# A change to a kernel

A Trainium2 kernel in raw Bass. Each change is traced through the code before it is run; then its result is given, and at the end why.

## The inputs

From the reference program:

~~~python
kernel_name = 'mk_flamingo_gated_d1_seqx_r4_9b02d5'
~~~

The reference program's inputs, by name, type and shape:

~~~text
x: float32 [1, 2048, 256]
ctx_1024: float32 [1, 1601, 256]
g_xattn: float32 [1]
g_ffn: float32 [1]
L0_xattn_ln_l_w: float32 [256]
L0_xattn_ln_l_b: float32 [256]
L0_xattn_ln_c_w: float32 [256]
L0_xattn_ln_c_b: float32 [256]
L0_xattn_Wq: float32 [256, 1024]
L0_xattn_Wkv: float32 [256, 2048]
L0_xattn_Wo: float32 [1024, 256]
L0_xattn_bo: float32 [256]
L0_ffn_w_gate: float32 [768, 256]
L0_ffn_w_up: float32 [768, 256]
L0_ffn_w_down: float32 [256, 768]
~~~

## The kernel

This version passes the check below. Parts that the changes do not touch are left out, as marked.

~~~python
from contextlib import ExitStack
import concourse.bass as bass
from concourse import mybir
ALU = mybir.AluOpType
ACT = mybir.ActivationFunctionType
AX_X = mybir.AxisListType.X
F32 = mybir.dt.float32
F32R = mybir.dt.float32r
I16 = mybir.dt.int16
I32 = mybir.dt.int32
U16T = mybir.dt.uint16
P = 128
N, S, DM = 2048, 1601, 256
H, DH = 16, 64
FF = 768
QB = 32
KT = DM // P
PAIRS = H // 2
NB = 512
NBS = N // NB
NT = N // P
ST = -(-S // P)
SLAST = S - (ST - 1) * P
FULL = S // P
HALF = P // 2
KEYS = FULL * P + HALF
CTXW = KEYS + HALF + 1
# ... lines 28 to 38 stand in the diff
CLIP = 11.0
EXP_LO, EXP_HI = 1.6701700790245659e-05, 59874.14171519782
MAGIC = 12582912.0
QMAX = 32767.0
ROOT_MAGIC = 1597463007.0
# ... lines 44 to 46 left out
FT = FF // P
WBLK = FF // QB
# ... lines 49 to 55 left out
def steps_of(t):
    return FULL + (t + 1) % 2
def tiles_to(t, st=0):
    return (2 * FULL + 1) * (t // 2) + (FULL + 1) * (t % 2) + st
def sums_to(t, n=0):
    return FULL * t + n
def sums_after(t, st):
    if t % 2 == 0:
        return sums_to(t, max(st, 1)) if st < FULL else sums_to(t + 1, 2)
    return sums_to(t, 1 if st < 2 else st + 1)
def tile_at(g):
    pair, st = divmod(g, 2 * FULL + 1)
    return (2 * pair, st) if st <= FULL else (2 * pair + 1, st - FULL - 1)
class Seg:
    def __init__(self, t0):
        self.t0 = t0
    def count(self, per_segment, c):
        return per_segment * self.t0 + c
    def next(self):
        return Seg(self.t0 + 1)
# ... lines 76 to 79 left out
def first_of(p):
    return ORDER.index((p, 0))
def last_of(p):
    return ORDER.index((p, NBS - 1))
def kv_blocks(t):
    if t < SEGS - 2 * NBS:
        return [(t // NBS + 1, t % NBS)] if t else [(1, 0)]
    return {WT0 - 3: [(PAIRS - 1, 0)], WT0 - 2: [(PAIRS - 1, 1)], WT0 - 1: [(PAIRS - 1, 2), (PAIRS - 1, 3)]}.get(t, [])
def turn_of(t):
    return next((i for i, segs in enumerate(DENS) if t in segs), None)
def turn_in(t):
    return next((i for i, segs in enumerate(DENS) if segs[-1] == t - 1), None)
def rows_turned(i):
    return sum(2 * len(segs) for segs in DENS[:i])
def y_segments(t):
    early = [t - 4] if 4 <= t <= WT0 + 2 else []
    return early + ([t - 2] if t > WT0 else [])
def scaled_in(t):
    if t == WT0:
        return [t - 3, t - 2]
    return [t - 3] if 3 <= t < WT0 else []
def segment_jobs(t):
    if t == 0:
        jobs = [(0, ("k", 0, 1)), (0, ("v", 0, 1)), (0, ("cT", 2, 0)), (0, ("cT", 2, 1)),
# ... lines 104 to 107 left out
        return jobs + [(8, ("kvl",)), (FULL, ("m", 1))]
    jobs = [(0, ("el",))] if t == 2 else []
    for p, b in kv_blocks(t):
        jobs += [(0, ("k", p, b)), (0, ("v", p, b))]
    if t + 1 < SEGS:
        jobs += [(0, ("q", t + 1))]
    for s in y_segments(t):
# ... lines 115 to 122 stand in the diff
def job_table():
    order = [("cT", 0, k) for k in range(KT)] + [("lT", 0, k) for k in range(KT)]
# ... lines 125 to 131 stand in the diff
    return JOBS[key] % 2
def place_of(key, seg):
    return JOBS[key] // 2
def attention_ffn(nc, x, ctx_rows, g_xattn, g_ffn, ln_l_w, ln_l_b, ln_c_w, ln_c_b,
                  Wq, Wkv, Wo, bo, w_gate, w_up, w_down, out):
# ... lines 137 to 139 left out
    with ExitStack() as ctx:
        def sb(name, shape, dt=F32, stack=ctx):
            return stack.enter_context(nc.sbuf_tensor(name, shape, dt))
        def sem(name):
            return ctx.enter_context(nc.semaphore(name))
        xacc = sb("xacc", [P, NT, DM])
        z = sb("z", [P, NT, DM])
        ident = sb("ident", [P, P])
        ones = sb("ones", [P, P])
        gates = sb("gates", [P, 2])
# ... lines 150 to 155 stand in the diff
        fst = sb("fst", [P, 5, 32])
        with ExitStack() as early:
            wkv_even = sb("wkv_even", [P, 2 * H * DH], stack=early)
        wdT = sb("wdT", [P, 2, FT, DM], F32R)
        with ExitStack() as early:
# ... lines 161 to 163 left out
        with ExitStack() as att:
# ... lines 165 to 168 left out
            e_buf = sb("e_buf", [P, E_BUFS, 2, NB], stack=att)
            acc = sb("acc", [P, 3, 2, NB], stack=att)
            rden = sb("rden", [P, 2, NB], stack=att)
            den_row = sb("den_row", [P, NB], stack=att)
            den_spread = sb("den_spread", [P, NB // QB], stack=att)
            inv_spread = sb("inv_spread", [P, NB // QB], stack=att)
            oT = sb("oT", [P, 5, NB], stack=att)
            wq_all = sb("wq_all", [P, KT, H * DH], stack=att)
            wl = sb("wl", [P, KT, QB], stack=att)
# ... lines 178 to 180 left out
            el_spread = sb("el_spread", [P, NB // QB], stack=att)
            el_cols = sb("el_cols", [P, 2, NBS], stack=att)
# ... lines 183 to 189 left out
            e_flat = e_buf[:, :, :, :].rearrange("p a b n -> p (a b n)")
            cblocks = [e_flat[:, 4 * 2 * NB:5 * 2 * NB], acc[:, 1, :, :].rearrange("p h n -> p (h n)"),
                       acc[:, 2, :, :].rearrange("p h n -> p (h n)"), e_flat[:, 5 * 2 * NB:5 * 2 * NB + DM]]
# ... lines 193 to 214 left out
        ps_s, ps_o, ps_m = ps[:, 0:4, :], ps[:, 4:6, :], ps[:, 6:8, :]
# ... lines 216 to 219 left out
        ident_zero, ident_done = sem("ident_zero"), sem("ident_done")
        dve_chain = sem("dve_chain")
        ctx_norm, lat_norm, lat_root, lat_pool = sem("ctx_norm"), sem("lat_norm"), sem("lat_root"), sem("lat_pool")
        w_inverse, w_scaled, w_round, w_quant = sem("w_inverse"), sem("w_scaled"), sem("w_round"), sem("w_quant")
# ... lines 224 to 227 left out
        ebc_landed, el_spread_landed, den_whole, o_fixed, o_part = sem("ebc_landed"), sem("el_spread_landed"), sem("den_whole"), sem("o_fixed"), sem("o_part")
        job_ready = [sem("job_ready0"), sem("job_ready1")]
        job_taken = [sem("job_taken0"), sem("job_taken1")]
        w_high = sem("w_high")
        scores_ready, exp_done, clip_done, pv_done = sem("scores_ready"), sem("exp_done"), sem("clip_done"), sem("pv_done")
        summed = sem("summed")
        o_half, o_out = sem("o_half"), sem("o_out")
        den_landed, inv_done, inv_stored, inv_landed = sem("den_landed"), sem("inv_done"), sem("inv_stored"), sem("inv_landed")
# ... lines 236 to 246 left out
        def await_job(eng, key, seg=None):
            eng.wait_ge(job_ready[bank_of(key)], place_of(key, seg) + 1)
        def await_taken(eng, key, seg=None):
            eng.wait_ge(job_taken[bank_of(key)], place_of(key, seg) + 1)
        def await_all_taken(eng, keys, seg=None):
            for bank in range(2):
                mine = [key for key in keys if bank_of(key) == bank]
                if mine:
                    await_taken(eng, max(mine, key=JOBS.get), seg)
# ... lines 256 to 276 left out
        def _(sp):
# ... lines 278 to 290 left out
            def load_pair(p, parity):
                for n, (w, at) in enumerate(((Wq, 0), (Wkv, 0), (Wkv, H * DH))):
                    sp.dma_start(wst[:, parity, n, :, :],
                                 w[:, bass.ds(P * p + at, P)].rearrange("(k q) n -> q k n", q=P)).then_inc(w_loaded[parity], 16)
# ... lines 295 to 306 left out
            def turn_last_key_weights():
                await_taken(sp, ("kvl",))
                for n in range(4):
                    sp.dma_start(kvl_rows[n:n + 1, :], el_one[QB * n:QB * n + 1, :]).then_inc(kvl_stored, 16)
# ... lines 311 to 315 left out
            def store_last_key():
                sp.wait_ge(el_clip, 1)
                for b in range(NBS):
                    sp.dma_start(el_rows[b, :, :], el_one[QB * b:QB * b + H, :]).then_inc(el_stored, 16)
                sp.wait_ge(el_stored, 16 * NBS)
                p, b = ORDER[SEGS - 1]
                for h in range(2):
                    sp.dma_start(el_cols[:, h, :], el_rows[b, 2 * p + h, :].rearrange("(q p) -> p q", p=P),
                                 allow_slow_non_contiguous=True).then_inc(el_cols_landed, 16)
            def load_last_key(t, j):
                p, b = ORDER[t]
                sp.wait_ge(wl_mult, KT)
                for h in range(2):
                    sp.dma_start(ebc[DH * h:DH * h + DH, j, :],
                                 el_rows[b, 2 * p + h:2 * p + h + 1, :].to_broadcast([DH, NB])).then_inc(ebc_landed, 16)
            def load_ffn_weights():
                await_taken(sp, ("lT", NBS - 1, 1))
# ... lines 333 to 337 left out
            def turn_denominator(i):
                segs = DENS[i]
                if i:
                    sp.wait_ge(inv_done, i)
                    sp.wait_ge(o_fixed, segs[0])
                for j, t in enumerate(segs):
                    p, b = ORDER[t]
                    load_last_key(t, j)
                    sp.dma_start(el_spread[2 * QB * j:2 * QB * j + 2 * QB, :],
                                 el_rows[b, 2 * p:2 * p + 2, :].rearrange("c (p e) -> (c p) e", p=QB)).then_inc(el_spread_landed, 16)
                if segs[-1] == SEGS - 2:
                    load_last_key(SEGS - 1, 1)
                await_taken(sp, ("den", segs[0]))
                rows = 2 * len(segs)
                for c in range(rows):
                    sp.dma_start(den_spread[QB * c:QB * c + QB, :],
                                 den_row[QB * c:QB * c + 1, :].rearrange("a (p e) -> a p e", p=QB)).then_inc(den_landed, 16)
                sp.wait_ge(inv_done, i + 1)
                sp.dma_start(inv_rows[0:rows, :].rearrange("c (p e) -> (c p) e", p=QB), inv_spread[0:QB * rows, :]).then_inc(inv_stored, 16)
# ... lines 357 to 361 left out
            def run(seg):
# ... lines 363 to 368 left out
                if seg.t0 % NBS == NBS - 1 and seg.t0 < SEGS - 2 * NBS:
                    p = (seg.t0 + 5) // NBS
                    await_taken(sp, ("q", seg.t0), seg)
                    sp.wait_ge(wo_scaled, p - 1)
                    load_pair(p, p % 2)
                if turn_in(seg.t0) is not None:
                    turn_denominator(turn_in(seg.t0))
# ... lines 376 to 383 left out
        def _(pool):
            pool.memset(ident[:, :], 0.0).then_inc(ident_zero, 1)
            pool.wait_ge(ident_zero, 1)
            pool.affine_select(out=ident[:, :], in_=ident[:, :], compare_op=ALU.not_equal, fill=1.0, base=0,
                               pattern=[[-1, P]], channel_multiplier=1).then_inc(ident_done, 1)
# ... lines 389 to 393 left out
            for t in range(4, NT):
                n = lat_at(t)
                pool.tensor_scalar(z[:, t, :], xacc[:, t, :], lnt[:, 1, n:n + 1], lnt[:, 3, n:n + 1],
                                   ALU.mult, ALU.add).then_inc(lat_pool, 1)
            pool.wait_ge(lat_norm, 4)
            pool.wait_ge(lat_pool, NT - 4)
            def run(seg):
                t0 = seg.t0
                p, b = ORDER[t0]
                if b == 0:
                    pool.wait_ge(w_loaded[p % 2], (p // 2 + 1) * 64)
                    if p >= 2:
                        await_job(pool, ("y", last_of(p - 2), 1), seg)
# ... lines 407 to 418 left out
        def _(act):
            act.wait_ge(in_small, 16 * 7)
            nc.scalar.activation(tg[:, :], gates[:, :], ACT.Tanh).then_inc(tanh_done, 1)
            def take_T(key, dst, n, w):
                k = key[2]
                await_job(act, key)
                nc.scalar.activation(dst[:, k, key[1] * NB:key[1] * NB + w], ps_m[:, bank_of(key), 0:w], ACT.Identity,
                                     bias=cols[:, n + 1, k:k + 1], scale=cols[:, n, k:k + 1]).then_inc(job_taken[bank_of(key)], 1)
            def q_take(seg, t):
                key = ("q", t)
                await_job(act, key, seg)
                nc.scalar.copy(qb[:, t % 2, :], ps_m[:, bank_of(key), :]).then_inc(job_taken[bank_of(key)], 1)
            def k_take(seg, p, b):
                key, w = ("k", p, b), cols_of(b)
                await_job(act, key, seg)
                nc.scalar.copy(kb[p % 2][:, b * NB:b * NB + w], ps_m[:, bank_of(key), 0:w]).then_inc(job_taken[bank_of(key)], 1)
            def v_take(seg, p, b):
                key = ("v", p, b)
                await_job(act, key, seg)
                if b < SB - 1:
                    nc.scalar.copy(vb[:, p % 2, 4 * b:4 * b + 4, :],
                                   ps_m[:, bank_of(key), :].rearrange("p (t n) -> p t n", n=P)).then_inc(job_taken[bank_of(key)], 1)
                else:
                    nc.scalar.copy(vb[:, p % 2, FULL, :], ps_m[:, bank_of(key), 0:P]).then_inc(job_taken[bank_of(key)], 1)
# ... lines 443 to 453 left out
            def w_take(m, j):
                key = ("wT", m, j)
                await_job(act, key)
                nc.scalar.copy(w_at(m, 0, j), ps_m[:, bank_of(key), :]).then_inc(w_high, 1)
            def den_take(seg, i):
                key = ("den", DENS[i][0])
                await_job(act, key, seg)
# ... lines 461 to 466 stand in the diff
                                     bias=lnt[:, 3, n:n + 1], scale=lnt[:, 1, n:n + 1]).then_inc(h_norm, 1)
            def half_out(seg, t):
                act.wait_ge(pv_done, tiles_to(t + 1))
                if t >= 5:
                    await_job(act, ("y", t - 5, 1), seg)
                nc.scalar.copy(oT[:, t % 5, :], ps_o[:, 0, :]).then_inc(o_half, 1)
            def shared_out(t):
                key = ("m", t)
                await_job(act, key)
                if t >= 5:
                    await_job(act, ("y", t - 5, 1))
                nc.scalar.copy(oT[:, t % 5, :], ps_m[:, bank_of(key), :]).then_inc(job_taken[bank_of(key)], 1)
            def kvl_take():
                key = ("kvl",)
                await_job(act, key)
                nc.scalar.copy(el_one[:, :], ps_m[:, bank_of(key), :]).then_inc(job_taken[bank_of(key)], 1)
            def el_take():
                key = ("el",)
                await_job(act, key)
                act.wait_ge(kvl_stored, 64)
                nc.scalar.activation(el_one[:, :], ps_m[:, bank_of(key), :], ACT.Exp,
                                     scale=float(DH) ** -0.5).then_inc(job_taken[bank_of(key)], 1)
            def run(seg):
                t0 = seg.t0
                for st in range(steps_of(t0)):
                    g = tiles_to(t0, st)
                    act.wait_ge(scores_ready, g + 1)
                    if g >= E_BUFS:
                        act.wait_ge(pv_done, g + 1 - E_BUFS)
                        act.wait_ge(summed, sums_after(*tile_at(g - E_BUFS)))
                    nc.scalar.activation(e_buf[:, g % E_BUFS, :, :], sc[:, g % 2, :, :], ACT.Exp,
# ... lines 498 to 520 left out
                    if st == 2:
                        if t0 == 2:
                            el_take()
                        for p, b in kv_blocks(t0):
                            k_take(seg, p, b)
                            v_take(seg, p, b)
                        if t0 + 1 < SEGS:
# ... lines 528 to 540 stand in the diff
                            h_normalise(n)
            segments(act, run)
            act.wait_ge(h_root, 3)
            for n in range(NT - NBS, NT - NBS + 2):
                h_normalise(n)
            nc.scalar.activation(warm[:, :], ones[:, 0:1], ACT.Sigmoid)
            act.wait_ge(scale_done, 1)
            for j in range(KT * NBS):
# ... lines 549 to 553 left out
                nc.scalar.copy(hT[:, 0, k, b * NB:(b + 1) * NB], h_piece(j)).then_inc(h_high, 1)
            half = FT * NBS
            def f1_take(c):
                m, f, b = f1_place(c)
                act.wait_ge(f1_ready, c + 1)
                nc.scalar.copy((gt, up)[m][:, f, b * NB:(b + 1) * NB], ps[:, c % 7, :]).then_inc(f1_out, 1)
# ... lines 560 to 580 left out
            for m in range(2):
                act.wait_ge(oi_done, m + 1)
                nc.scalar.copy(ohl[:, 0, 0, :, P * m:P * m + P], oi[:, 0, :, P * m:P * m + P]).then_inc(o_high, 1)
            for g in range(1, GROUPS):
# ... lines 585 to 587 left out
                nc.scalar.copy(ohl[:, g % 2, 0, :, :], oi[:, g % 2, :, :]).then_inc(o_high, 1)
        @block.vector
        def _(dve):
            chain = [0]
            def link(ins):
                chain[0] += 1
                ins.then_inc(dve_chain, 1)
                dve.wait_ge(dve_chain, chain[0])
            def moments(at, src, ready=None):
                for n, a in enumerate(src):
                    if ready and n in ready:
                        dve.wait_ge(ready[n], 16)
# ... lines 600 to 615 left out
            def normalise(at, src, dst, done):
                for n, (a, b) in enumerate(zip(src, dst)):
                    r = a.shape[0]
                    dve.tensor_scalar(b, a, mv[0:r, at + n, 0:1], lnt[0:r, 1, at + n:at + n + 1],
                                      ALU.subtract, ALU.mult).then_inc(done, 1)
            def top(dst, src):
                return dve.tensor_reduce(dst, src, AX_X, ALU.max, apply_absolute_value=True)
            def root_step(first, end, k):
                dve.wait_ge(dve_chain, chain[0])
                a, y, u, m = (lnt[:, j, first:end] for j in range(4))
                if k == 0:
                    ins = dve.tensor_scalar(a, mv[:, first:end, 1], 1.0, EPS, ALU.mult, ALU.add)
                elif k == 1:
                    ins = dve.tensor_scalar(y.bitcast(I32), a.bitcast(I32), 1, None, ALU.logical_shift_right)
                elif k == 2:
                    ins = dve.tensor_scalar(y.bitcast(I32), y.bitcast(I32), -1.0, ROOT_MAGIC, ALU.mult, ALU.add)
                elif k == 3 + 3 * NEWTON:
# ... lines 633 to 635 left out
                elif k % 3 == 0:
                    ins = dve.tensor_tensor(u, y, y, ALU.mult)
                elif k % 3 == 1:
                    ins = dve.scalar_tensor_tensor(out=u, in0=u, scalar=-0.5, in1=a, op0=ALU.mult, op1=ALU.mult)
                else:
                    ins = dve.scalar_tensor_tensor(out=y, in0=u, scalar=1.5, in1=y, op0=ALU.add, op1=ALU.mult)
# ... lines 642 to 649 left out
            def norm_piece(t0, st, place):
                if (t0, st, place) in ((SEGS - 3, 4, 1), (SEGS - 2, 4, 1), (SEGS - 1, 3, 1)):
                    b = t0 - (SEGS - 3)
                    for half in range(2):
                        await_taken(dve, ("y", t0 - 2, half))
                    moments(LN3 + 4 * b, rows_of_block(b))
                k = 2 * (st - 5) + place
                if t0 == SEGS - 2 and 0 <= k <= 3 + 3 * NEWTON:
                    root_step(LN3, LN3 + 2 * NBS, k)
                k += 2
                if t0 == SEGS - 1 and 0 <= k <= 3 + 3 * NEWTON:
                    root_step(LN3 + 2 * NBS, LN3 + 3 * NBS, k)
                if t0 == SEGS - 1 and place == 1 and st in (1, 2):
# ... lines 663 to 668 stand in the diff
            twice = (1.0 + EPS, EPS * EPS)
            moments(ctx_at(0), crows[0:4] + lrows[0:4], {0: in_ctx[0], 4: in_x[0]})
            inverse_root((ctx_at(0), lat_at(0), 1.0, EPS), (lat_at(0), ctx_at(4), *twice))
            normalise(ctx_at(0), crows[0:4], crows[0:4], ctx_norm)
            normalise(lat_at(0), lrows[0:4], [z[:, t, :] for t in range(4)], lat_norm)
# ... lines 674 to 676 left out
            def first_norms(st):
                if st == 0:
                    normalise(ctx_at(12), crows[12:], crows[12:], ctx_norm)
                    moments(lat_at(4), lrows[4:8], {0: in_x[1]})
                if st == 1:
                    moments(lat_at(8), lrows[8:], {0: in_x[2], 4: in_x[3]})
# ... lines 683 to 710 stand in the diff
                else:
# ... lines 712 to 717 stand in the diff
                dve.wait_ge(summed, sums_to(t, 1 if t % 2 else FULL - 1))
                dve.wait_ge(clip_done, tiles_to(even, FULL + 1))
                a = acc[rows, t % 3, :, :]
                dve.tensor_tensor(a, a, e_buf[rows, tiles_to(even, FULL) % E_BUFS, :, :], ALU.add).then_inc(summed, 1)
            def w_last_key(k):
# ... lines 723 to 725 left out
            def w_last_key_sum(k):
                dve.wait_ge(wl_mult, k + 1)
                dve.tensor_reduce(wl[:, k, 0:H], wq_all[:, k, :].rearrange("p (h d) -> p h d", d=DH), AX_X, ALU.add).then_inc(wl_done, 1)
            def clip_last_key():
                await_taken(dve, ("el",))
                dve.tensor_scalar(el_one[:, :], el_one[:, :], EXP_LO, EXP_HI, ALU.max, ALU.min).then_inc(el_clip, 1)
            def add_bias(b):
                dve.wait_ge(bias_scaled, 1)
                dve.wait_ge(lat_pool, NT - 4)
                rows = xacc[:, 4 * b:4 * b + 4, :]
                dve.tensor_tensor(rows, rows, bo_t[:, :].unsqueeze(1).to_broadcast([P, 4, DM]), ALU.add).then_inc(bias_added, 1)
            def invert_spread(i):
                dve.wait_ge(den_landed, 16 * rows_turned(i + 1))
                dve.wait_ge(el_spread_landed, 8 * rows_turned(i + 1))
                rows = 2 * QB * len(DENS[i])
                dve.tensor_tensor(den_spread[0:rows, :], den_spread[0:rows, :], el_spread[0:rows, :], ALU.add).then_inc(den_whole, 1)
                dve.wait_ge(den_whole, i + 1)
                dve.reciprocal(inv_spread[0:rows, :], den_spread[0:rows, :]).then_inc(inv_done, 1)
            def add_last_key(t, j):
                p = ORDER[t][0]
                dve.wait_ge(vl_landed, 16)
                dve.wait_ge(ebc_landed, 32 * (t + 1))
                dve.wait_ge(o_out, t + 1) if t < SEGS - 1 else await_taken(dve, ("m", t))
                dve.scalar_tensor_tensor(out=oT[:, t % 5, :], in0=ebc[:, j, :], scalar=vl[:, p:p + 1], in1=oT[:, t % 5, :],
                                         op0=ALU.mult, op1=ALU.add).then_inc(o_fixed, 1)
            def scale_out(seg, t):
                i = turn_of(t)
                dve.wait_ge(inv_landed, 16 * rows_turned(i + 1))
                dve.wait_ge(o_fixed, t + 1)
                dve.tensor_tensor(oT[:, t % 5, :], oT[:, t % 5, :], rden[:, DENS[i].index(t), :], ALU.mult).then_inc(norm_done, 1)
            def join_part(t):
                if t == SEGS - 1:
                    dve.wait_ge(o_fixed, SEGS)
                else:
                    await_taken(dve, ("m", t))
                dve.wait_ge(pv_done, tiles_to(t + 1))
                dve.tensor_tensor(oT[:, t % 5, :], ps_o[:, 0, :], oT[:, t % 5, :], ALU.add).then_inc(o_part, 1)
            def join_out(t):
# ... lines 764 to 767 left out
                dve.tensor_tensor(oT[:, t % 5, :], ps_o[:, 1, :], oT[:, t % 5, :], ALU.add).then_inc(o_out, 1)
            def add_y(seg, t, half):
                key = ("y", t, half)
                n0 = 4 * ORDER[t][1] + 2 * half
                await_job(dve, key, seg)
# ... lines 773 to 775 left out
                dve.tensor_tensor(dst, ps_m[:, bank_of(key), :].rearrange("p (t d) -> p t d", d=DM), dst,
                                  ALU.add).then_inc(job_taken[bank_of(key)], 1)
            def run(seg):
                t0 = seg.t0
                for st in range(steps_of(t0)):
                    g = tiles_to(t0, st)
                    if st == 1 and t0 >= 2 and t0 % 2 == 0:
                        join_part(t0 - 1)
                    dve.wait_ge(exp_done, g + 1)
# ... lines 785 to 791 stand in the diff
                    elif st == 0 and t0:
                        add_e(Seg(t0 - 1), FULL - 1)
                    elif st == 1 and t0:
                        join_out(t0 - 1)
                    if t0 == 0:
                        first_norms(st)
                    if t0 == 0 and 8 <= st < 8 + NBS:
                        add_bias(st - 8)
                    if st == 6 and turn_in(t0) is not None:
                        invert_spread(turn_in(t0))
                    if st == (2 if kv_blocks(t0) else 1):
# ... lines 803 to 813 stand in the diff
                            w_last_key(k)
                        for k in range(KT):
# ... lines 816 to 841 stand in the diff
            for half in range(2):
                dst = xacc[:, n + 2 * half:n + 2 * half + 2, :]
                dve.wait_ge(y_last_ready, half + 1)
                dve.tensor_tensor(dst, ps_s[:, half, :].rearrange("p (t d) -> p t d", d=DM), dst, ALU.add).then_inc(y_last_taken, 1)
            h_tops(NBS - 2)
# ... lines 847 to 854 stand in the diff
            for half in range(2):
                dve.wait_ge(heads_ready, half + 1)
                for h in range(2):
                    for q in (2 * half, 2 * half + 1):
                        dve.wait_ge(y_last_taken, (2 if h == 0 else 2 + 4 * half + q % 2 + 1))
                        dve.scalar_tensor_tensor(out=xacc[:, n + q, :], in0=ps[:, 2 + 2 * h + half, DM * (q % 2):DM * (q % 2) + DM],
                                                 scalar=inv_last[:, h, q:q + 1], in1=xacc[:, n + q, :],
                                                 op0=ALU.mult, op1=ALU.add).then_inc(y_last_taken, 1)
            dve.wait_ge(y_last_taken, 2 + 2 * NBS)
            moments(at, [xacc[:, t, :] for t in range(n, NT)])
            for k in range(4 + 3 * NEWTON):
                root_step(at, at + NBS, k)
            normalise(at + 2, [xacc[:, n + 2, :], xacc[:, n + 3, :]], [z[:, n + 2, :], z[:, n + 3, :]], h_norm)
            h_tops(NBS - 1)
            def scale_of(n, w, pieces, turn):
# ... lines 870 to 873 left out
                link(top(most, ps[:, 7, 0:P * w].rearrange("p (w q) -> p w q", q=P)))
                link(dve.scalar_tensor_tensor(out=raw, in0=most, scalar=1.0 / QMAX, in1=real, op0=ALU.mult, op1=ALU.mult))
                link(dve.tensor_scalar(scale, raw, 1e-12, None, ALU.max))
                link(dve.reciprocal(inverse, scale))
# ... lines 878 to 882 left out
            link(dve.tensor_scalar(pre[:, 1:3], pre[:, 1:3], fsc[:, 0, 1:2], None, ALU.mult))
# ... lines 884 to 939 left out
            def result(g):
                dve.wait_ge(f2_ready, g + 1)
                dve.scalar_tensor_tensor(out=z[:, 2 * g:2 * g + 2, :], in0=ps[:, g % 4, :].rearrange("p (t d) -> p t d", d=DM),
                                         scalar=fsc[:, 4, 3:4], in1=xacc[:, 2 * g:2 * g + 2, :],
                                         op0=ALU.mult, op1=ALU.add).then_inc(f2_out, 1)
            def last_result(m):
                g = GROUPS - 1
                dve.wait_ge(f2_ready, g + 1 + m)
                dve.scalar_tensor_tensor(out=z[:, 2 * g + m, :], in0=ps[:, (g + m) % 4, 0:DM], scalar=fsc[:, 4, 3:4],
                                         in1=xacc[:, 2 * g + m, :], op0=ALU.mult, op1=ALU.add).then_inc(f2_out, 1)
# ... lines 950 to 961 left out
        def _(pe):
            def bank_free(key, seg=None):
                n = place_of(key, seg)
                if JOBS[key] >= 2:
                    pe.wait_ge(job_taken[bank_of(key)], n)
                return ps_m[:, bank_of(key), :]
            def transposes(key, tiles, apart=P):
                bank = bank_free(key)
                for i, (r, src) in enumerate(tiles):
                    ins = pe.transpose(bank[:, apart * i:apart * i + r], src, ident[0:r, 0:r])
                ins.then_inc(job_ready[bank_of(key)], 1)
            def q_job(seg, t, at):
                bank = bank_free(("q", t), seg)
                pe.wait_ge(w_loaded[at[0]], at[1])
# ... lines 976 to 978 left out
                for k in range(KT):
                    ins = pe.matmul(bank, wst[:, at[0], 0, k, :], latT[:, k, b * NB:(b + 1) * NB], start=(k == 0), stop=(k == KT - 1))
                ins.then_inc(job_ready[bank_of(("q", t))], 1)
            def k_job(seg, p, b, at):
                key, w = ("k", p, b), cols_of(b)
                bank = bank_free(key, seg)
                pe.wait_ge(w_loaded[at[0]], at[1])
                if p == 0:
                    await_all_taken(pe, [("cT", b, k) for k in range(KT)])
                for k in range(KT):
                    ins = pe.matmul(bank[:, 0:w], wst[:, at[0], 1, k, :], ctxT[:, k, b * NB:b * NB + w], start=(k == 0), stop=(k == KT - 1))
                ins.then_inc(job_ready[bank_of(key)], 1)
            def v_job(seg, p, b, at):
                key = ("v", p, b)
                bank = bank_free(key, seg)
                for i, st in enumerate(range(4 * b, min(4 * b + 4, ST))):
                    for k in range(KT):
                        ins = pe.matmul(bank[:, P * i:P * i + P], ctxT[:, k, P * st:P * st + P], wst[:, at[0], 2, k, :],
                                        start=(k == 0), stop=(k == KT - 1))
                ins.then_inc(job_ready[bank_of(key)], 1)
            def den_job(seg, segs):
                bank = bank_free(("den", segs[0]), seg)
                pe.wait_ge(summed, sums_to(segs[-1] + 1))
                for j, t in enumerate(segs):
                    for h in range(2):
# ... lines 1004 to 1017 stand in the diff
                bank = bank_free(key, seg)
                s = Seg(t)
                pe.wait_ge(norm_done, s.count(1, 1))
                p = ORDER[t][0]
                pe.wait_ge(wo_scaled, p + 1)
                for m in range(2):
                    n0 = P * (2 * half + m)
                    ins = pe.matmul(bank[:, DM * m:DM * m + DM], oT[:, t % 5, n0:n0 + P], wo_g[:, p % 2, :], start=True, stop=True)
                ins.then_inc(job_ready[bank_of(key)], 1)
            def y_last(t, half):
                pe.wait_ge(norm_done, SEGS - 1)
                pe.wait_ge(exp_done, tiles_to(SEGS))
# ... lines 1030 to 1034 left out
            def y_heads(t, half):
                pe.wait_ge(o_out, SEGS)
                for m in range(2):
                    n0 = P * (2 * half + m)
                    for h in range(2):
                        rows = slice(DH * h, DH * h + DH)
                        ins = pe.matmul(ps[:, 2 + 2 * h + half, DM * m:DM * m + DM], oT[rows, t % 5, n0:n0 + P],
                                        wo_g[rows, ORDER[t][0] % 2, :], start=True, stop=True)
# ... lines 1043 to 1046 left out
            def kvl_job():
                key = ("kvl",)
                bank = bank_free(key)
                pe.wait_ge(in_wkv, 16 * KT)
                for k in range(KT):
                    for n in range(4):
                        ins = pe.matmul(bank[QB * n:QB * n + QB, :], ctxT[:, k, CTXW - 1:CTXW].to_broadcast([P, QB]),
                                        wkv_all[k][:, NB * n:NB * n + NB], start=(k == 0), stop=(k == KT - 1))
                ins.then_inc(job_ready[bank_of(key)], 1)
            def el_job():
                key = ("el",)
                bank = bank_free(key)
                pe.wait_ge(wl_done, KT)
                await_all_taken(pe, [("lT", b, k) for b in range(NBS) for k in range(KT)])
                for k in range(KT):
                    for b in range(NBS):
                        ins = pe.matmul(bank[QB * b:QB * b + QB, :], wl[:, k, :], latT[:, k, b * NB:(b + 1) * NB],
                                        start=(k == 0), stop=(k == KT - 1))
                ins.then_inc(job_ready[bank_of(key)], 1)
            def scores(seg, st):
# ... lines 1067 to 1071 left out
                if t0 == 0 and st % 4 == 0:
                    await_taken(pe, ("k", 0, st // 4))
# ... lines 1074 to 1077 left out
                for half in range(2):
                    t = t0 + half if st == FULL else t0
                    key0 = P * st if st == FULL else P * st + HALF * half
                    for h in range(2):
                        rows = slice(DH * h, DH * h + DH)
# ... lines 1083 to 1085 left out
            def values(seg, st):
                t0 = seg.t0
                g, (p, b) = tiles_to(t0, st), ORDER[t0]
                if st % 4 == 0 and b == 0:
                    await_taken(pe, ("v", p, st // 4), seg)
# ... lines 1091 to 1093 left out
                for half in range(2):
                    rows = slice(HALF * half, HALF * half + HALF)
                    for h in range(2):
                        ins = pe.matmul(ps_o[DH * h:DH * h + DH, half, :], vb[rows, p % 2, st, DH * h:DH * h + DH],
                                        e_buf[rows, g % E_BUFS, h, :], start=(st == 0),
                                        stop=(st == FULL - 1 and (half == 1 or t0 % 2 == 1)))
                ins.then_inc(pv_done, 1)
            def shared_values(t):
                g, key = tiles_to(t, FULL), ("m", t + 1)
                bank = bank_free(key)
                pairs = [ORDER[t][0], ORDER[t + 1][0]]
                await_taken(pe, ("v", pairs[1], SB - 1))
                pe.wait_ge(clip_done, g + 1)
                rows = slice(HALF, P)
                for h in range(2):
                    ins = pe.matmul(bank[DH * h:DH * h + DH, :], vb[rows, pairs[1] % 2, FULL, DH * h:DH * h + DH],
                                    e_buf[rows, g % E_BUFS, h, :], start=True, stop=True)
                ins.then_inc(job_ready[bank_of(key)], 1)
                rows = slice(0, HALF)
                for h in range(2):
                    ins = pe.matmul(ps_o[DH * h:DH * h + DH, 0, :], vb[rows, pairs[0] % 2, FULL, DH * h:DH * h + DH],
                                    e_buf[rows, g % E_BUFS, h, :], start=False, stop=True)
                ins.then_inc(pv_done, 1)
            pe.wait_ge(ident_done, 1)
# ... lines 1118 to 1135 left out
            q_job(None, 0, loaded(0, None))
            v_job(None, 0, 0, loaded(0, None))
            scores(Seg(0), 0)
            scores(Seg(0), 1)
            for k in range(KT):
# ... lines 1141 to 1147 stand in the diff
                        k, f = n // FT, n % FT
                        at = DM * (FT * m + f) + P * k
                        tiles.append((P, zf[:, at:at + P]))
                    else:
                        f, d = n // KT, n % KT
                        tiles.append((P, wpiece[4 + d][:, P * f:P * f + P]))
                transposes(key, tiles)
            def run(seg):
                t0 = seg.t0
                steps = steps_of(t0)
                for st in range(steps):
                    if st + 2 < steps:
                        scores(seg, st + 2)
                    elif t0 + 1 < SEGS:
                        scores(seg.next(), st + 2 - steps)
                    if st == FULL:
                        shared_values(t0)
                        continue
                    for key in [k for at, k in segment_jobs(t0) if at == st]:
                        kind = key[0]
                        if kind == "den":
                            den_job(seg, DENS[turn_in(t0)])
                        elif kind == "q":
                            q_job(seg, t0 + 1, loaded(ORDER[t0 + 1][0], seg))
                        elif kind == "k":
                            k_job(seg, key[1], key[2], loaded(key[1], seg))
                        elif kind == "v":
                            v_job(seg, key[1], key[2], loaded(key[1], seg))
                        elif kind == "y":
                            y_job(seg, key[1], key[2])
                        elif kind == "cT":
                            ctx_transpose(key[1], key[2])
                        elif kind == "lT":
                            lat_transpose(key[1], key[2])
                        elif kind == "kvl":
                            kvl_job()
                        elif kind == "el":
                            el_job()
# ... lines 1186 to 1191 stand in the diff
                for _ in range(n):
                    pe.matmul(ps[:, bank, NB - P:NB], ident[:, :], ident[:, :], start=True, stop=True)
            y_last(SEGS - 2, 0)
            y_last(SEGS - 2, 1)
            den_last()
            y_heads(SEGS - 1, 0)
            y_heads(SEGS - 1, 1)
            pe.wait_ge(y_last_taken, 2)
            keep_clock(0, 11)
            def spread_max(n, w, turn):
# ... lines 1202 to 1204 left out
                for j in range(w):
                    ins = pe.matmul(ps[:, 7, P * j:P * j + P], fsc[:, n + j, 0:1].to_broadcast([P, P]), ident[:, :],
# ... lines 1207 to 1213 left out
            for j in range(KT * NBS):
# ... lines 1215 to 1222 left out
                for i in range(4):
                    ins = pe.transpose(ps[:, j, P * i:P * i + P], z[:, 4 * b + i, P * k:P * k + P], ident[:, :])
# ... lines 1225 to 1254 left out
            for g in range(GROUPS):
                bank = [ps[:, g % 4, DM * m:DM * m + DM] for m in range(2)]
# ... lines 1257 to 1295 left out
~~~

## The check

Each version is built for the chip and then run in the instruction-level simulator with its race detector on. The run must end, and the outputs must be finite and agree with the reference within bounds. A version can fail by a data race, a semaphore race, a deadlock, NaN or inf, wrong values, a read of memory that it has not written, or a refusal by the build. The simulator fills memory that was never written with NaN and refuses most reads of bytes that still belong to an earlier tile.

## Change 1, to the kernel above

~~~diff
--- before.py
+++ after.py
@@ -28,11 +28,17 @@
 SB = -(-S // NB)
 LN3 = ST + NT
 SEGS = PAIRS * NBS
-WQ0 = SEGS // 2 - 2
+PREP0 = 7
+PREP = (4, 5, 0, 1, 2, 3)
 ORDER = [(t // NBS, t % NBS) for t in range(SEGS - 2 * NBS)]
 ORDER += [(PAIRS - 2, b) for b in range(NBS - 1)] + [(PAIRS - 1, b) for b in range(NBS - 1)]
 ORDER += [(PAIRS - 2, NBS - 1), (PAIRS - 1, NBS - 1)]
 WT0 = ORDER.index((PAIRS - 1, 0))
+TURNED = (2, 0, 1)
+WT_AT = {14: [(2, 0)], 15: [(2, 1)], 16: [(2, 2)],
+         WT0: [(0, 0), (0, 1)], WT0 + 1: [(0, 2), (1, 0)], WT0 + 2: [(1, 1), (1, 2)]}
+WT_ORDER = [key for t in sorted(WT_AT) for key in WT_AT[t]]
+ROWS_AT = FULL - 4
 DENS = [(t, t + 1) for t in range(0, WT0 - 1, 2)] + [(t,) for t in range(WT0 - 1, SEGS - 1)]
 E_BUFS = 6
 EPS = 1e-5
@@ -115,8 +121,7 @@
         jobs += [(0, ("y", s, 0)), (0, ("y", s, 1))]
     if turn_in(t) is not None:
         jobs += [(0, ("den", DENS[turn_in(t)][0]))]
-    if WT0 <= t < WT0 + 3:
-        jobs += [(0, ("wT", t - WT0, j)) for j in range(3)]
+    jobs += [(0, ("wT", m, j)) for m, j in WT_AT.get(t, [])]
     if t % 2 == 0:
         jobs += [(FULL, ("m", t + 1))]
     return jobs
@@ -125,7 +130,7 @@
     order += [("k", 0, 0), ("q", 0), ("v", 0, 0)] + [("cT", 1, k) for k in range(KT)]
     for t in range(SEGS):
         order += [key for _, key in segment_jobs(t)]
-    order += [("den", SEGS - 1)]
+    order += [("rows",), ("den", SEGS - 1)]
     return {key: n for n, key in enumerate(order)}
 JOBS = job_table()
 def bank_of(key):
@@ -150,6 +155,7 @@
         tg = sb("tg", [P, 2])
         cols = sb("cols", [P, 4, KT])
         bo_t = sb("bo_t", [P, DM])
+        pick = sb("pick", [P, 2])
         stats = sb("stats", [P, LN3 + NT, 6])
         mv = sb("mv", [P, LN3 + NT, 2])
         lnt = sb("lnt", [P, 4, LN3 + NT])
@@ -461,6 +467,10 @@
                 if i:
                     act.wait_ge(den_landed, 16 * rows_turned(i))
                 nc.scalar.copy(den_row[:, :], ps_m[:, bank_of(key), :]).then_inc(job_taken[bank_of(key)], 1)
+            def rows_take():
+                await_job(act, ("rows",))
+                act.wait_ge(den_landed, 16 * rows_turned(len(DENS)))
+                nc.scalar.copy(den_row[:, :], ps_m[:, bank_of(("rows",)), :]).then_inc(job_taken[bank_of(("rows",))], 1)
             def h_normalise(t):
                 n = LN3 + t
                 nc.scalar.activation(z[:, t, :], xacc[:, t, :], ACT.Identity,
@@ -528,13 +538,14 @@
                             q_take(seg, t0 + 1)
                         if turn_in(t0) is not None:
                             den_take(seg, turn_in(t0))
-                        if WT0 <= t0 < WT0 + 3:
-                            for j in range(3):
-                                w_take(t0 - WT0, j)
+                        for m, j in WT_AT.get(t0, []):
+                            w_take(m, j)
                     if t0 == SEGS - 1 and st == 0:
                         act.wait_ge(h_root, 1)
                         for n in range(2 * NBS):
                             h_normalise(n)
+                    if t0 == SEGS - 1 and st == ROWS_AT + 3:
+                        rows_take()
                     if t0 == SEGS - 1 and st == steps_of(t0) - 1:
                         act.wait_ge(h_root, 2)
                         for n in range(2 * NBS, 3 * NBS):
@@ -663,6 +674,8 @@
                     h_tops(st - 1)
             link(dve.memset(ones[:, :], 1.0))
             dve.memset(wl[:, :, H:QB], 0.0)
+            dve.wait_ge(ident_done, 1)
+            link(dve.tensor_tensor(pick[:, :], ident[:, 0:2 * QB:QB], ident[:, 2 * QB:4 * QB:QB], ALU.add))
             link(dve.memset(mv[:, ctx_at(ST - 1), :], 1.0))
             crows = [cblocks[t // 4][0:rows_of(t), t % 4, :] for t in range(ST)]
             lrows = [xacc[:, t, :] for t in range(NT)]
@@ -683,28 +696,31 @@
                     inverse_root((lat_at(4), LN3, *twice))
                     dve.scalar_tensor_tensor(out=lnt[:, 3, lat_at(4):LN3], in0=mv[:, lat_at(4):LN3, 0], scalar=-1.0,
                                              in1=lnt[:, 1, lat_at(4):LN3], op0=ALU.mult, op1=ALU.mult).then_inc(lat_root, 1)
-            def w_scales(w):
+            def w_scales(n):
+                w = PREP[n]
                 blocks = wpiece[w].rearrange("p (n e) -> p n e", e=QB)
                 dve.wait_ge(in_w, 64)
                 link(top(wsc[:, w, 0, :], blocks))
                 link(dve.tensor_scalar(wsc[:, w, 1, :], wsc[:, w, 0, :], 1.0 / WMAX, 1e-12, ALU.mult, ALU.max))
                 dve.reciprocal(wsc[:, w, 2, :], wsc[:, w, 1, :]).then_inc(w_inverse, 1)
-            def w_integers(w):
-                dve.wait_ge(w_scaled, w + 1)
+            def w_integers(n):
+                w = PREP[n]
+                dve.wait_ge(w_scaled, n + 1)
                 dve.tensor_scalar(wpiece[w], wpiece[w], MAGIC, MAGIC, ALU.add, ALU.subtract).then_inc(w_round, 1)
             def w_low(m, j):
                 key = ("wT", m, j)
-                dve.wait_ge(w_high, 3 * m + j + 1)
+                dve.wait_ge(w_high, WT_ORDER.index((m, j)) + 1)
                 dve.tensor_tensor(w_at(m, 1, j), ps_m[:, bank_of(key), :], w_at(m, 0, j).bitcast(F32),
                                   ALU.subtract).then_inc(job_taken[bank_of(key)], 1)
-            def w_multiply(w, row, ready, done):
+            def w_multiply(n, row, ready, done):
+                w = PREP[n]
                 blocks = wpiece[w].rearrange("p (n e) -> p n e", e=QB)
-                dve.wait_ge(ready, w + 1)
+                dve.wait_ge(ready, n + 1)
                 dve.tensor_tensor(blocks, blocks, wsc[:, w, row, :].unsqueeze(2).to_broadcast([P, WBLK, QB]),
                                   ALU.mult).then_inc(done, 1)
             def add_e(seg, st):
                 t0 = seg.t0
-                n = 1 if st == 1 else st + t0 % 2
+                n = 1 if st == 1 else st + t0 % 2 - (2 if t0 == SEGS - 1 and st > ROWS_AT + 1 else 0)
                 a = acc[:, t0 % 3, :, :]
                 if st == 1:
                     a = e_buf[:, tiles_to(t0) % E_BUFS, :, :]
@@ -712,6 +728,8 @@
                     dve.wait_ge(summed, sums_to(t0, n - 1))
                 dve.wait_ge(clip_done, tiles_to(t0, st + 1))
                 dve.tensor_tensor(acc[:, t0 % 3, :, :], a, e_buf[:, tiles_to(t0, st) % E_BUFS, :, :], ALU.add).then_inc(summed, 1)
+            def by_rows(t, st):
+                return t == SEGS - 1 and ROWS_AT <= st < ROWS_AT + 2
             def add_shared(t):
                 even = t - t % 2
                 rows = slice(HALF * (t % 2), HALF * (t % 2) + HALF)
@@ -785,7 +803,7 @@
                     tile = e_buf[:, g % E_BUFS, :, :]
                     dve.tensor_scalar(tile, tile, EXP_LO, EXP_HI, ALU.max, ALU.min).then_inc(clip_done, 1)
                     norm_piece(t0, st, 0)
-                    if st >= 2:
+                    if st >= 2 and not by_rows(t0, st - 1):
                         add_e(seg, st - 1)
                     elif st == 0 and t0 % 2:
                         add_shared(t0 - 1)
@@ -803,11 +821,7 @@
                         for t in scaled_in(t0):
                             add_last_key(t, DENS[turn_of(t)].index(t))
                             scale_out(seg, t)
-                    if st == 10 and turn_in(t0) is not None and t0 >= WT0:
-                        add_last_key(t0 - 1, 0)
-                    if st == 10 and t0 == SEGS - 1:
-                        add_last_key(t0, 1)
-                    if st == 11 and turn_in(t0) is not None and t0 >= WT0:
+                    if st == FULL - 1 and WT0 <= t0 < SEGS - 1:
                         scale_out(seg, t0 - 1)
                     if t0 == 1 and st == 2:
                         for k in range(KT):
@@ -816,26 +830,33 @@
                             w_last_key_sum(k)
                     if t0 == 2 and st == 2:
                         clip_last_key()
-                    if st == 2 and WQ0 <= t0 < WQ0 + 12 and (t0 - WQ0) % 2 == 0:
-                        w = (t0 - WQ0) // 2
-                        w_scales(w)
-                        w_multiply(w, 2, w_inverse, w_scaled)
                     if st == (2 if kv_blocks(t0) else 1):
                         for t in y_segments(t0):
                             add_y(seg, t, 0)
                             add_y(seg, t, 1)
-                    if st == 2 and WQ0 <= t0 < WQ0 + 12 and (t0 - WQ0) % 2 == 0:
-                        w_integers(w)
-                        w_multiply(w, 1, w_round, w_quant)
-                    if st == 2 and WT0 <= t0 < WT0 + 3:
-                        for j in range(3):
-                            w_low(t0 - WT0, j)
+                    if st == 2:
+                        for m, j in WT_AT.get(t0, []):
+                            w_low(m, j)
+                    if st == 2 and PREP0 <= t0 < PREP0 + 3 * len(PREP):
+                        n, third = divmod(t0 - PREP0, 3)
+                        if third == 0:
+                            w_scales(n)
+                        elif third == 1:
+                            w_multiply(n, 2, w_inverse, w_scaled)
+                        else:
+                            w_integers(n)
+                            w_multiply(n, 1, w_round, w_quant)
+                    if st == 2 and t0 >= WT0:
+                        add_last_key(t0 - 1, 0)
+                        if t0 == SEGS - 1:
+                            add_last_key(t0, 1)
                     if st == 2 and t0 % 2:
                         add_shared(t0)
                     norm_piece(t0, st, 1)
             segments(dve, run)
             t = SEGS - 1
             add_e(Seg(t), FULL - 1)
+            scale_out(Seg(t), t - 1)
             join_part(t)
             join_out(t)
             n, at = NT - NBS, LN3 + NT - NBS
@@ -847,8 +868,8 @@
             den_bank = bank_of(("den", t))
             await_job(dve, ("den", t))
             dve.wait_ge(el_cols_landed, 32)
-            link(dve.tensor_tensor(el_cols[:, :, :].rearrange("p h q -> p (h q)"), ps_m[:, den_bank, 0:2 * NBS],
-                                   el_cols[:, :, :].rearrange("p h q -> p (h q)"), ALU.add))
+            link(dve.tensor_tensor(el_cols[:, :, :], ps_m[:, den_bank, 0:2 * NBS].rearrange("p (q h) -> p h q", h=2),
+                                   el_cols[:, :, :], ALU.add))
             dve.reciprocal(inv_last[:, :, :].rearrange("p h q -> p (h q)"),
                            el_cols[:, :, :].rearrange("p h q -> p (h q)")).then_inc(job_taken[den_bank], 1)
             await_taken(dve, ("den", t))
@@ -1004,14 +1025,25 @@
                         at = QB * (2 * j + h)
                         ins = pe.matmul(bank[at:at + QB, :], ones[:, 0:QB], acc[:, t % 3, h, :], start=True, stop=True)
                 ins.then_inc(job_ready[bank_of(("den", segs[0]))], 1)
+            def rows_job(t, st):
+                bank = bank_free(("rows",))
+                for j in range(2):
+                    for h in range(2):
+                        at = QB * (2 * j + h)
+                        ins = pe.matmul(bank[at:at + QB, :], ones[:, 0:QB], e_buf[:, tiles_to(t, st + j) % E_BUFS, h, :],
+                                        start=True, stop=True)
+                ins.then_inc(job_ready[bank_of(("rows",))], 1)
             def den_last():
                 t = SEGS - 1
                 bank = bank_free(("den", t))
-                pe.wait_ge(summed, sums_to(t + 1))
+                await_taken(pe, ("rows",))
+                for q in range(NBS):
+                    pe.matmul(bank[:, 2 * q:2 * q + 2], den_row[:, P * q:P * q + P], pick[:, :], start=True, stop=False)
+                pe.wait_ge(summed, sums_to(t + 1) - 2)
                 for q in range(NBS):
                     for h in range(2):
-                        ins = pe.matmul(bank[:, NBS * h + q:NBS * h + q + 1], acc[:, t % 3, h, P * q:P * q + P], ones[:, 0:1],
-                                        start=True, stop=True)
+                        ins = pe.matmul(bank[:, 2 * q + h:2 * q + h + 1], acc[:, t % 3, h, P * q:P * q + P], ones[:, 0:1],
+                                        start=False, stop=True)
                 ins.then_inc(job_ready[bank_of(("den", t))], 1)
             def y_job(seg, t, half):
                 key = ("y", t, half)
@@ -1141,7 +1173,7 @@
                 ctx_transpose(1, k)
             def w_transposes(key):
                 _, m, j = key
-                pe.wait_ge(w_quant, 2 * m + 2)
+                pe.wait_ge(w_quant, 2 * TURNED.index(m) + 2)
                 tiles = []
                 for n in range(4 * j, 4 * j + 4):
                     if m < 2:
@@ -1186,6 +1218,8 @@
                         else:
                             w_transposes(key)
                     values(seg, st)
+                    if t0 == SEGS - 1 and st == ROWS_AT + 1:
+                        rows_job(t0, ROWS_AT)
             segments(pe, run)
             end = Seg(SEGS)
             def keep_clock(bank, n):
~~~

### Trace

**Step 1. Hunks in order.**
- Constants: `PREP0`, `PREP`, `TURNED`, `WT_AT`, `WT_ORDER`, `ROWS_AT = FULL - 4` (8) are new and `WQ0` goes.
- `segment_jobs`: "wT" jobs follow `WT_AT`. `job_table`: a new `("rows",)` job before `("den", 31)`, on one `ps_m` bank.
- `pick` [P,2] is allocated.
- ACT: `rows_take` copies the rows bank to `den_row` at t0=31, st=11; `w_take` follows `WT_AT`.
- DVE start: `pick` is built from `ident`.
- DVE weights: indices pass through `PREP`, and `w_low` waits on `WT_ORDER`.
- DVE sums: `add_e` renumbers, and `by_rows` skips steps 8 and 9 of segment 31.
- DVE run: `add_last_key`, `scale_out` and the weight stages move.
- Tail: `scale_out(30)` goes after the segments; `el_cols` reads columns as (q h).
- PE: `rows_job`, a rewritten `den_last`, and the `w_quant` threshold.

**Step 2. Numbers.** S=1601 gives ST=13, FULL=12; SEGS=32; ORDER places (7,0) at 27, so WT0=27. Segment 31 has steps 0..11. DENS has 13 pairs, (0,1) to (24,25), then 26..30 singly: 18 turns.

**Step 3. Do the sums of segment 31 still count?** The order is `add_e` 1 at st 2, `add_shared(31)` at the end of st 2, then `add_e` 2..7, which makes 8. At st 9 and 10 the `not by_rows` test fails, and the `elif` arms need st 0 or 1, so nothing runs. At st 11, `add_e(10)` has n = 10+1-2 = 9 and waits for 8. The final `add_e(11)` has n = 10 and waits for 9. The total is 10, which `sums_to(t + 1) - 2` matches. ACT's largest reuse test is g=399, so tile 393 = (31,5), wanting 6 sums; these exist by then. The count closes.

**Step 4. Rows job.** Tiles 8 and 9 of segment 31 are g=396 and 397, slots 0 and 1; the last g is 399, so no exp overwrites them. The clip wait for `values(seg, 9)` lies in left-out lines 1091-1093. The four matmuls write quadrants 0, 32, 64 and 96 of one bank, each with its own `start=True`. A zero region is bank × quadrant, so these do not disturb each other. Quadrants hold (8,h0), (8,h1), (9,h0), (9,h1).

**Step 5. `pick`.** `ident[:, 0:64:32]` is columns 0 and 32; the second slice is columns 64 and 96. Thus `pick[:,0]` selects rows 0 and 64 (h0), and `pick[:,1]` rows 32 and 96 (h1). `dve.wait_ge(ident_done, 1)` orders the read of `ident`, and the pool's memset and select wait for nothing on DVE. Correct.

**Step 6. Can `rows_take` race on `den_row` or stall?** The last DMA reads of `den_row` are those of turn 17; `den_landed` at 16*rows_turned(18) covers them. PE issues rows at st 9, before ACT's st 11 needs it. `den_last` has `await_taken(pe, ("rows",))`, so its read follows the copy.

**Step 7. The groups in `den_last`.** The first loop, on one bank and all four quadrants:
`pe.matmul(bank[:, 2 * q:2 * q + 2], den_row[...], pick[:, :], start=True, stop=False)`.
- q=0: clears the bank's bits, writes columns 0-1, sets their bits.
- q=1: `start=True` clears the bits of the whole 2 KiB bank on all quadrants, columns 0-1 included; then sets columns 2-3.
- q=2: clears again, sets 4-5.
- q=3: clears again, sets 6-7.

After the loop the data of all eight columns are there, but only columns 6-7 have bits set. The Trainium skill (PSUM — Partial Sum Buffer) states that a first matmul clears bits over the whole bank × written quadrants, and that a later matmul without that flag overwrites where the bit is clear; two open groups there cannot both use it.

The second loop: `pe.matmul(bank[:, 2 * q + h:2 * q + h + 1], acc[...], ones[:, 0:1], start=False, stop=True)`.
- q=0, h=0: bit clear, so column 0 is overwritten with the `acc` sum alone; the rows part is lost.
- Columns 1..5: likewise.
- Columns 6 and 7: bits set, added properly.

Does anything restore the bits between the loops? Only `pe.wait_ge(summed, ...)` stands there. So query sub-blocks 0, 1 and 2 of segment 31 get denominators without tiles 8 and 9.

**Step 8. Size.** The missing part is 256 of 1601 keys, about 16%, so `inv_last` is about 19% too large for 384 rows and two heads of pair 7. `y_heads` products are scaled by `inv_last` into `xacc`, and the FFN follows. All values are finite: the remaining sum is positive, so no division by zero.

**Step 9. Reader layout.** `ps_m[..., 0:8].rearrange("p (q h) -> p h q", h=2)` agrees with column 2q+h. One PSUM input and one SBUF input: legal.

**Step 10. Weight stages.** Index n runs at t = 7+3n, 8+3n, 9+3n; n=5 ends at 24. `w_quant` reaches 2 at t=12 (pieces 4, 5), 4 at 18, 6 at 24. Transposes of m=2 at 14..16 want 2, m=0 at 27 wants 4, m=1 at 28 wants 6. `w_high` follows ACT's order, which is `WT_ORDER`. `wdT` takes `wkv_even`'s freed space; the printed reader of the key/value weights on PE is `kvl_job` in segment 0, long before t=14. Where SP issues the `in_w` loads is left out, so the earlier wait at t=7 cannot be fully checked.

**Step 11. Moved `add_last_key`: a deadlock at st 2?** At t0=27 it handles 26; SP needs `o_fixed` ≥ 26, met by `scaled_in(27)` = [24, 25] at st 1. At t0=28 SP needs `inv_done` 14, from st 6 of 27. At t0=31, `add_last_key(31, 1)` waits for m(31) taken. Job order m(31), y(29,0), y(29,1) puts y(29,1) on m's bank, and `add_y(29)` already ran at st 1, so m(31) was taken by then. `o_fixed` reaches 32 before `join_part(31)`. `scale_out(30)` follows `inv_done` 18 from st 6. No cycle shows.

**Step 12. Weighing.** The one certain fault is in step 7, and it is not a matter of schedule: PE issues the four starts in program order every time. Ordering, sums and job counts hold on the printed lines. The doubt is whether the bounds catch a 19% excess in two heads over 384 rows, since gates and averaging over many keys shrink it, plus the unseen `in_w` placement. Forecast: the run ends, with finite but wrong outputs in the last query block.

Verdict before the run: it gives wrong values (chance of passing: 8 in 100).

### Result

The version failed with a semaphore race.

~~~text
SemaphoreRace: DVE (I-5578) waits for semaphore $138 ebc_landed >= 992, which can be met by SP (I-479) (incremented it to 976), SP (I-480) (incremented it to 992) and also by SP (I-483) (incremented it to 1008), SP (I-484) (incremented it to 1024): on hardware the wait may pass after either.
~~~

## Trying a fix

DVE waits for `ebc_landed` >= 992, which is `32 * (t + 1)` for t=30. I-479 and I-480 load segment 30 and reach 976 and 992; I-483 and I-484, from `load_last_key(SEGS - 1, 1)`, reach 1008 and 1024. SP issues all four without waiting for DVE, so increments of the last two can fill the count. The change moved this wait from step 10 to step 2 of segment 31, ahead of `invert_spread(17)`, whose waits on later DMAs used to precede it. The repair must count everything in flight: waiting for all 1024 costs no extra dependency, since `add_last_key(31, 1)` follows at once. Loads of 27 to 30 wait for `o_fixed`; earlier pairs follow their inversion. Separately, step 7's fault, which this message hid, would remain: one `start=True` per bank cures it.

~~~diff
--- before.py
+++ after.py
@@ -763,5 +763,5 @@
                 p = ORDER[t][0]
                 dve.wait_ge(vl_landed, 16)
-                dve.wait_ge(ebc_landed, 32 * (t + 1))
+                dve.wait_ge(ebc_landed, 32 * (t + 1 if t < SEGS - 2 else SEGS))
                 dve.wait_ge(o_out, t + 1) if t < SEGS - 1 else await_taken(dve, ("m", t))
                 dve.scalar_tensor_tensor(out=oT[:, t % 5, :], in0=ebc[:, j, :], scalar=vl[:, p:p + 1], in1=oT[:, t % 5, :],
@@ -1039,5 +1039,5 @@
                 await_taken(pe, ("rows",))
                 for q in range(NBS):
-                    pe.matmul(bank[:, 2 * q:2 * q + 2], den_row[:, P * q:P * q + P], pick[:, :], start=True, stop=False)
+                    pe.matmul(bank[:, 2 * q:2 * q + 2], den_row[:, P * q:P * q + P], pick[:, :], start=(q == 0), stop=False)
                 pe.wait_ge(summed, sums_to(t + 1) - 2)
                 for q in range(NBS):
~~~

1024 is the full total of `ebc_landed`, so no other increment can satisfy the wait. SP issues segment 31's loads before it waits for `("den", 30)`, so no cycle appears. In `den_last`, q=0 clears all quadrants of the bank, later columns find clear bits and overwrite, and the `acc` products then add to set bits. The remaining risk is another early wait in segment 31 or in the left-out SP and weight lines; a pass is likely. Chance of passing: 84 in 100.

The patched version stopped with an error in the simulator.

~~~text
RuntimeError: I-11315: start=False matmul into ps outside an open accumulation group in that PSUM bank (none started, already stopped, or the data belongs to another group): missing start=True?
~~~

### A second try, on top of the first

The first try's `ebc_landed` wait is no longer reported; its patch of `den_last` fell short and now shows. It put `start=True` at q=0 only, so q=1 to 3 wrote columns 2 to 7 with `start=False`. The second loop's first product carries `stop=True`, and seven more follow with `start=False`. The message names no column, so which product I-11315 is stays open. Clear bits would make the writes of q=1 to 3 right as arithmetic, but the check refused a `start=False` outside an open group. The repair tried here opens, adds to and closes one column before the next start clears the bank's bits. For each q and h, the `den_row` product with one column of `pick` starts the group, and the `acc` product stops it, as `v_job` does with its columns.

~~~diff
--- before.py
+++ after.py
@@ -1038,9 +1038,9 @@
                 bank = bank_free(("den", t))
                 await_taken(pe, ("rows",))
-                for q in range(NBS):
-                    pe.matmul(bank[:, 2 * q:2 * q + 2], den_row[:, P * q:P * q + P], pick[:, :], start=(q == 0), stop=False)
                 pe.wait_ge(summed, sums_to(t + 1) - 2)
                 for q in range(NBS):
                     for h in range(2):
+                        pe.matmul(bank[:, 2 * q + h:2 * q + h + 1], den_row[:, P * q:P * q + P], pick[:, h:h + 1],
+                                  start=True, stop=False)
                         ins = pe.matmul(bank[:, 2 * q + h:2 * q + h + 1], acc[:, t % 3, h, P * q:P * q + P], ones[:, 0:1],
                                         start=False, stop=True)
~~~

Each column now has its own group with both matmuls on identical addresses. A later start clears only bits of finished columns, whose data stay, so all eight sums are whole and match the reader's `(q h)` layout. The last instruction still raises `job_ready` once. The rows products now follow the `summed` wait, which PE needed anyway, so no new cycle appears. The remaining risk is a fault after `den_last` that the stopped run never reached. Chance of passing: 88 in 100.

The patched version passed the check.

The pass confirms the two hunks together; neither was tested alone, and nothing ran on a chip. Both faults are cured. Given up: `add_last_key(30, 0)` also waits for segment 31's loads, so "costs no extra dependency" is false, and the `pick` products lose their place before the `summed` wait. "Without waiting for DVE" is false: all four follow `sp.wait_ge(o_fixed, segs[0])`. What is missing is an order between the second pair and DVE's wait on `ebc_landed`. "One `start=True` per bank cures it", as first patched, with `stop=True` on every product of the second loop, was refused by the check. "Must count everything in flight" is too strong: calling after `invert_spread(17)` would likely also do, since the kernel before the change does so and passes the check.

## Why change 1 failed

For a wait for at least a count of DMA increments, an uncounted one that the waiter does not already know to have landed is safe only when it is ordered after the wait or after the increments that the wait counted. By the DMA page of the Trainium skill, two DMAs in flight on one semaphore let a partial count pass, so a chip could read stale `ebc[:, 0, :]` (not run). What likely protected the old place was the `den_landed` wait, on DMAs issued after all the `ebc` loads.

The second fault falls under the PSUM page: a start clears the bits of the whole bank in the quadrants written, and a later product without it overwrites there. In the second run the check also refused a `start=False` outside an open group.

The trace in hindsight. Step 11 went wrong. It asked of the moved `add_last_key` only "a deadlock at st 2?" and never asked which DMAs could fill the count it waits for. Step 12's "Ordering, sums and job counts hold on the printed lines" was then false. The printed code sufficed: the `load_last_key(SEGS - 1, 1)` line in `turn_denominator`, with no wait on `ebc_landed` ahead of it, and a DVE wait now four steps before the `den_landed` wait of `invert_spread`.

Step 7's fault is a separate one. The race stopped the first run, so the loss of the row sums was never seen as wrong values (not run). The second run refused a rewrite of those starts and does not measure that loss either. The patched version does not have the fault. Step 12 called it "The one certain fault" and forecast that "the run ends" with wrong outputs; that forecast was false, because the race stopped the run.

To carry over. When a wait on a DMA semaphore is moved earlier, list every DMA that may already be in flight on that semaphore at the new place, and find the wait that used to stand ahead of the moved one. A check for deadlock alone does not answer this.
